# A change to a kernel

A Trainium2 kernel in raw Bass. Each change is traced through the code before it is run; then its result is given, and at the end why.

## The inputs

From the reference program:

~~~python
kernel_name = 'mk_dlrm_tower_d1_rec_r8_baf3f6'
~~~

The reference program's inputs, by name, type and shape:

~~~text
dense_ctx: float32 [512, 16]
ids: int32 [512, 39]
tbl_0: float32 [125000, 16]
tbl_1: float32 [1250, 16]
tbl_2: float32 [125000, 16]
tbl_3: float32 [125000, 16]
tbl_4: float32 [1000, 16]
tbl_5: float32 [1000, 16]
tbl_6: float32 [1000, 16]
tbl_7: float32 [12500, 16]
tbl_8: float32 [125000, 16]
tbl_9: float32 [125000, 16]
tbl_10: float32 [125000, 16]
tbl_11: float32 [1000, 16]
tbl_12: float32 [1250, 16]
tbl_13: float32 [12500, 16]
tbl_14: float32 [125000, 16]
tbl_15: float32 [125000, 16]
tbl_16: float32 [1000, 16]
tbl_17: float32 [1250, 16]
tbl_18: float32 [12500, 16]
tbl_19: float32 [1250, 16]
tbl_20: float32 [1250, 16]
tbl_21: float32 [1250, 16]
tbl_22: float32 [12500, 16]
tbl_23: float32 [125000, 16]
tbl_24: float32 [12500, 16]
tbl_25: float32 [12500, 16]
tbl_26: float32 [1000, 16]
tbl_27: float32 [1250, 16]
tbl_28: float32 [1000, 16]
tbl_29: float32 [12500, 16]
tbl_30: float32 [1000, 16]
tbl_31: float32 [1000, 16]
tbl_32: float32 [125000, 16]
tbl_33: float32 [125000, 16]
tbl_34: float32 [1000, 16]
tbl_35: float32 [1250, 16]
tbl_36: float32 [125000, 16]
tbl_37: float32 [12500, 16]
tbl_38: float32 [12500, 16]
W_top1: float32 [272, 512]
b_top1: float32 [512]
W_top2: float32 [512, 256]
b_top2: float32 [256]
W_top3: float32 [256, 1]
L0_rec_W0: float32 [128, 1521]
L0_rec_W1: float32 [128, 4992]
~~~

## The kernel

This version passes the check below. Parts that the changes do not touch are left out, as marked.

~~~python
from contextlib import ExitStack
import numpy as np
import concourse.bass as bass
from concourse import mybir
F32 = mybir.dt.float32
F32R = mybir.dt.float32r
I32 = mybir.dt.int32
ALU = mybir.AluOpType
ACT = mybir.ActivationFunctionType
P = 128
B, F, D, H = 512, 39, 16, 128
M1, M2, DENSE = 512, 256, 16
TILES = B // P
CB = 512 // D
COLS = P // CB
NG, GB = 4, 8
GF = F + 1
CHUNKS = 6
LEFT = F * (F + 1) // 2 - CHUNKS * P
STEPS = 4
SLOTS = COLS * STEPS
SPLIT = 2 * F
PARTS = 3
PF = F // PARTS
LAST = STEPS - 1
LROWS = 96
def base_fields():
    extra = list(range(LEFT, LEFT + P - 3 * F))
    return [p % 32 for p in range(96)] + [32 + (p % 7) for p in range(21)] + extra
def pair_tables():
    base = base_fields()
# ... lines 32 to 48 left out
            v = came[v]
    left = {v: sorted(out[v] - {v})[0] for v in range(LEFT)}
    rest = {v: sorted(out[v] - ({left[v]} if v in left else set())) for v in range(F)}
    partner = [[rest[base[p]].pop(0) for p in range(P)] for _ in range(CHUNKS)]
    return partner, left
def t_uses(first):
    uses = ([] if first else [("xT", -1)]) + [("eT", q) for q in range(4)] + [("base", 0)]
    for c in range(COLS):
        if c > 0:
            uses.append(("xT", c - 1))
        if c + 1 < COLS:
            uses.append(("base", c + 1))
        if c == 1 and not first:
            uses.append(("zT", 0))
        uses.append(("tr", c))
    return uses
T_FIRST, T_LATER, T_END = t_uses(True), t_uses(False), [("xT", -1), ("zT", 0)]
def count(tile, per_tile, k):
    return k if tile is None else tile * per_tile + (per_tile + k)
def t_count(tile, use, end=False):
    if tile is None:
        return T_FIRST.index(use) + 1
    return tile * len(T_LATER) + (len(T_FIRST) + (T_END if end else T_LATER).index(use) + 1)
def build(nc, ids, dense_t, sel, ident, ones_col, w0a, w0b, w1, wt1, wt2, wt3, b1, b2, tables, out):
    ctx = ExitStack()
    with ctx:
        def sb(name, shape, dt=F32):
            return ctx.enter_context(nc.sbuf_tensor(name, shape, dt))
        def ps(name, shape):
            return ctx.enter_context(nc.psum_tensor(name, shape, F32))
        def sem(name):
            return ctx.enter_context(nc.semaphore(name))
# ... lines 81 to 83 left out
        emb_split = sb("emb_split", [P, SPLIT, D])
        embT = sb("embT", [SPLIT, P, D], F32R)
        sel_r = sb("sel_r", [SPLIT, (CHUNKS + 2) * P], F32R)
        ident_sb = sb("ident_sb", [P, P])
# ... lines 88 to 117 left out
        sel_sb = prod[0:SPLIT, 2, :, :].rearrange("p a n -> p (a n)")
        h1 = prod[:, 0:2, :, :].rearrange("p s a n -> p (s a) n")
        h2 = prod[:, 2, :, :]
        sel_ps = [ps(f"sel_ps{i}", [P, 2, 512]) for i in range(2)]
        x1_ps = ps("x1_ps", [P, 512])
        t_ps = ps("t_ps", [P, 512])
        g_ps = ps("g_ps", [P, 512])
        z_ps = ps("z_ps", [P, 512])
        ids_in = sem("ids_in")
        consts_in = sem("consts_in")
        w1_in = sem("w1_in")
        tower_in = sem("tower_in")
        idx_ready = sem("idx_ready")
        look_up_begun = sem("look_up_begun")
# ... lines 132 to 136 left out
        w1_hi_done = sem("w1_hi_done")
        w1_lo_done = sem("w1_lo_done")
        diag_zero = sem("diag_zero")
        diag_ready = sem("diag_ready")
        emb_hi_done = sem("emb_hi_done")
        emb_lo_done = sem("emb_lo_done")
        t_full = sem("t_full")
        xT_hi_done = sem("xT_hi_done")
        t_free = sem("t_free")
        sel_done = sem("sel_done")
        mult_done = sem("mult_done")
        hi_done = sem("hi_done")
        lo_done = sem("lo_done")
        main_done = sem("main_done")
        x1_taken = sem("x1_taken")
        diag_in = [sem(f"diag_in{i}") for i in range(2)]
        g_done = sem("g_done")
        g_hi_done = sem("g_hi_done")
        g_taken = sem("g_taken")
        z_done = sem("z_done")
        z_part_done = sem("z_part_done")
        z_sum_done = sem("z_sum_done")
# ... lines 159 to 168 left out
        def _(sp):
# ... lines 170 to 173 left out
            sp.dma_start(w0b_sb, w0b).then_inc(consts_in, 16)
            sp.dma_start(ident_sb[:, :], ident).then_inc(consts_in, 16)
            sp.dma_start(ones_sb[:, :], ones_col).then_inc(consts_in, 16)
            for p in range(PARTS):
# ... lines 178 to 188 left out
            def diagonals(tile):
                for c in range(COLS):
                    sp.wait_ge(t_free, t_count(tile, ("tr", c)))
                    for g in range(GB):
                        rows = slice(g * D, (g + 1) * D)
                        sp.dma_start(e_diag[c % 2][rows, :, :, g, 0:F].bitcast(F32),
                                     e_rows[rows, :, :].rearrange("p n (s f) -> p n s f", s=2),
                                     ).then_inc(diag_in[c % 2], 16)
            diagonals(None)
            with sp.Fori(0, TILES - 1) as u:
# ... lines 199 to 203 left out
        def _(pool):
            pool.wait_ge(ids_in, 16)
            def look_up(tile):
                first = 0 if tile is None else (tile + 1) * F
                for p in range(PARTS):
                    if tile is not None:
                        pool.wait_ge(emb_lo_done, tile * PARTS + (p + 1))
                    nc.gpsimd.tensor_copy(idx[:, p * PF:(p + 1) * PF],
                                          ids_sb[:, bass.ds(first + p * PF, PF)]).then_inc(idx_ready, 1)
                    pool.wait_ge(idx_ready, count(tile, PARTS, p + 1))
                    pool.sem_inc(look_up_begun, 1)
                    for f in range(p * PF, (p + 1) * PF):
# ... lines 216 to 223 left out
        def _(pe):
            def selector(c):
                return sel_r[:, c * P:(c + 1) * P]
            def column(c):
                return embT[:, c * CB:(c + 1) * CB, :].rearrange("p b d -> p (b d)")
            def t_turn(tile, use, end=False):
                if tile is not None or use != T_FIRST[0]:
                    pe.wait_ge(t_free, count_before(tile, use, end))
            def count_before(tile, use, end):
                if tile is None:
                    return T_FIRST.index(use)
                return tile * len(T_LATER) + (len(T_FIRST) + (T_END if end else T_LATER).index(use))
            def transpose_emb(tile, q):
                t_turn(tile, ("eT", q))
                if q == 0:
                    pe.wait_ge(emb_lo_done, count(tile, PARTS, PARTS))
                for k in range(4):
                    mm = nc.tensor.transpose(t_ps[0:SPLIT, k * P:(k + 1) * P], emb_split[:, :, 4 * q + k],
                                             ident_sb[:, :])
                mm.then_inc(t_full, 1)
            def base_rows(tile, c):
                t_turn(tile, ("base", c))
                nc.tensor.matmul(t_ps[:, :], selector(0), column(c), start=True, stop=True).then_inc(t_full, 1)
            def emb_rows(tile, c):
                t_turn(tile, ("tr", c))
                for g in range(NG):
                    b0 = c * CB + g * GB
                    mm = nc.tensor.transpose(
                        t_ps[:, g * SPLIT:(g + 1) * SPLIT],
                        embT[:, b0:b0 + GB, :].rearrange("p b d -> p (b d)").bitcast(F32),
                        ident_sb[0:SPLIT, 0:SPLIT])
                mm.then_inc(t_full, 1)
            def transpose_x1(tile, c, end=False):
                t_turn(tile, ("xT", c), end)
                pe.wait_ge(x1_taken, count(tile, COLS, c + 1))
                for g in range(NG):
                    mm = nc.tensor.transpose(t_ps[:, g * P:(g + 1) * P], x1_sb[:, g * P:(g + 1) * P],
                                             ident_sb[:, :])
                mm.then_inc(t_full, 1)
            def partners(tile, n):
                c, s = divmod(n, STEPS)
                if tile is not None or n >= 2:
                    pe.wait_ge(mult_done, count(tile, SLOTS, n - 1))
                if n == 0:
                    pe.wait_ge(t_free, t_count(tile, ("eT", 3)))
                    if tile is None:
                        pe.wait_ge(sel_ready, 1)
                if s < LAST:
                    for a in range(2):
                        mm = nc.tensor.matmul(sel_ps[s % 2][:, a, :], selector(1 + 2 * s + a), column(c),
                                              start=True, stop=True)
                else:
                    mm = nc.tensor.matmul(sel_ps[s % 2][0:LROWS, 0, :], selector(1 + CHUNKS)[:, 0:LROWS],
                                          column(c), start=True, stop=True)
                mm.then_inc(sel_done, 1)
            def main(tile, n):
                c, s = divmod(n, STEPS)
                if tile is None and n == 0:
                    pe.wait_ge(w0_ready, 1)
                if s == 0 and (tile is not None or c > 0):
                    pe.wait_ge(x1_taken, count(tile, COLS, c))
                pe.wait_ge(lo_done, count(tile, SLOTS, n + 1))
                if s < LAST:
                    for a in range(2):
                        k = 2 * s + a
                        hi, lo = prod_hi[:, s, a, :], prod_lo[:, s, a, :]
                        nc.tensor.matmul(x1_ps[:, :], w0_hi[:, k, :], hi, start=(k == 0), stop=False)
                        nc.tensor.matmul(x1_ps[:, :], w0_hi[:, k, :], lo, start=False, stop=False)
                        mm = nc.tensor.matmul(x1_ps[:, :], w0_lo[:, k, :], hi, start=False, stop=False)
                else:
                    mm = nc.tensor.matmul(x1_ps[:, :], w0_hi[0:LROWS, CHUNKS, :], prod_hi[0:LROWS, s, 0, :],
                                          start=False, stop=True)
                mm.then_inc(main_done, 1)
            def gram(tile, c, g, end=False):
                if g == 0:
                    pe.wait_ge(t_free, t_count(tile, ("xT", c), end))
                    if c < 0:
                        pe.wait_ge(diag_in[1], tile * (2 * 16 * GB) + 2 * 16 * GB)
                    else:
                        pe.wait_ge(diag_in[c % 2], count(tile, 2 * 16 * GB, 16 * GB * (c // 2 + 1)))
                if tile is not None or c > 0 or g > 0:
                    pe.wait_ge(g_taken, count(tile, SLOTS, NG * c + g))
                o = g_ps[:, 0:GB * GF]
                e_hi = e_diag[c % 2][:, g, 0, :, :].rearrange("p b f -> p (b f)")
                e_lo = e_diag[c % 2][:, g, 1, :, :].rearrange("p b f -> p (b f)")
                nc.tensor.matmul(o, x1T_hi[:, g, :], e_hi, start=True, stop=False)
                nc.tensor.matmul(o, x1T_hi[:, g, :], e_lo, start=False, stop=False)
                nc.tensor.matmul(o, x1T_lo[:, g, :], e_hi, start=False, stop=True).then_inc(g_done, 1)
            def layer2(tile, j0, j1):
                if j0 == 0:
                    pe.wait_ge(g_taken, count(tile, SLOTS, 0))
                for j in range(j0, j1):
                    w = w1_hl[:, j, :, :].rearrange("p s h -> p (s h)")
                    nc.tensor.matmul(z_ps[:, 0:2 * H], gram_hi[:, j, :], w, start=(j == 0), stop=False)
                    mm = nc.tensor.matmul(z_ps[:, 0:2 * H], gram_lo[:, j, :], w, start=False,
                                          stop=(j == F - 1))
                if j1 == F:
                    mm.then_inc(z_done, 1)
            def transpose_z2(tile, end=False):
                t_turn(tile, ("zT", 0), end)
                pe.wait_ge(z_sum_done, tile + 1)
                nc.tensor.transpose(t_ps[:, 0:P], z2_rows[:, :], ident_sb[:, :]).then_inc(t_full, 1)
            def do_tile(tile):
                later = tile is not None
                if later:
                    transpose_x1(tile, -1)
                    gram(tile, -1, 0)
                    gram(tile, -1, 1)
                transpose_emb(tile, 0)
                if later:
                    gram(tile, -1, 2)
                transpose_emb(tile, 1)
                if later:
                    gram(tile, -1, 3)
                transpose_emb(tile, 2)
                transpose_emb(tile, 3)
                partners(tile, 0)
                base_rows(tile, 0)
                partners(tile, 1)
                if later:
                    layer2(tile, 0, 15)
                for n in range(SLOTS):
                    c, s = divmod(n, STEPS)
                    if s == 3 and c > 0:
                        gram(tile, c - 1, 2)
                    if n + 2 < SLOTS:
                        partners(tile, n + 2)
                    main(tile, n)
                    if c == 0 and later:
                        layer2(tile, 15 + 6 * s, 15 + 6 * (s + 1))
                    if s == 0 and c > 0:
                        transpose_x1(tile, c - 1)
                    if s == 1:
                        if c > 0:
                            gram(tile, c - 1, 0)
                        if c + 1 < COLS:
                            base_rows(tile, c + 1)
                        if c == 1 and later:
                            transpose_z2(tile)
                    if s == 2:
                        if c > 0:
                            gram(tile, c - 1, 1)
                        emb_rows(tile, c)
                    if s == 3 and c > 0:
                        gram(tile, c - 1, 3)
            pe.wait_ge(consts_in, 80)
            do_tile(None)
            pe.wait_ge(w1_lo_done, PARTS)
            with pe.Fori(0, TILES - 1) as u:
                do_tile(u)
            end = TILES - 1
            transpose_x1(end, -1, True)
            for g in range(NG):
                gram(end, -1, g, True)
            layer2(end, 0, F)
            transpose_z2(end, True)
            pe.wait_ge(tower_in, 7 * 16)
            pe.wait_ge(t_free, t_count(end, ("zT", 0), True))
            for m in range(M1 // P):
                o = sel_ps[m // 2][:, m % 2, :]
                cols = slice(m * P, (m + 1) * P)
                nc.tensor.matmul(o, wt1_sb[:, 0, cols], z1T[:, :], start=True, stop=False)
                nc.tensor.matmul(o, wt1_sb[:, 1, cols], z2T[:, :], start=False, stop=False)
                nc.tensor.matmul(o, wt1d_sb[:, cols], denseT[:, :], start=False, stop=True).then_inc(h1_ps_done, 1)
            for m in range(M2 // P):
                o = [x1_ps, g_ps][m]
                for k in range(M1 // P):
                    pe.wait_ge(h1_done, k + 1)
                    mm = nc.tensor.matmul(o[:, :], wt2_sb[:, k, m * P:(m + 1) * P], h1[:, k, :],
                                          start=(k == 0), stop=(k == M1 // P - 1))
                mm.then_inc(h2_ps_done, 1)
            for k in range(M2 // P):
                pe.wait_ge(h2_done, k + 1)
                mm = nc.tensor.matmul(t_ps[0:1, :], wt3_sb[:, k:k + 1], h2[:, k, :],
                                      start=(k == 0), stop=(k == M2 // P - 1))
            mm.then_inc(y_ps_done, 1)
        @block.scalar
        def _(act):
            def copy(o, i):
                return nc.scalar.activation(o, i, ACT.Copy)
            def split_emb(tile):
                for p in range(PARTS):
                    act.wait_ge(looked_up[p], count(tile, 16 * PF, 16 * PF))
                    fields = slice(p * PF, (p + 1) * PF)
                    copy(emb_split[:, fields, :].bitcast(F32R),
                         emb[:, p * PF * D:(p + 1) * PF * D].rearrange("p (f d) -> p f d", d=D),
                         ).then_inc(emb_hi_done, 1)
            def take_embT(tile, q):
                act.wait_ge(t_full, t_count(tile, ("eT", q)))
                copy(embT[:, :, 4 * q:4 * q + 4].rearrange("p b d -> p d b"),
                     t_ps[0:SPLIT, :].rearrange("p (d b) -> p d b", d=4)).then_inc(t_free, 1)
            def take_base(tile, c):
                act.wait_ge(t_full, t_count(tile, ("base", c)))
                if tile is not None or c >= 2:
                    act.wait_ge(mult_done, count(tile, SLOTS, STEPS * (c - 1)))
                copy(base_sb[:, c % 2, :], t_ps[:, :]).then_inc(t_free, 1)
            def take_emb_rows(tile, c):
                act.wait_ge(t_full, t_count(tile, ("tr", c)))
                if tile is not None or c > 0:
                    if c % 2:
                        act.wait_ge(diag_in[0], count(tile, 2 * 16 * GB, 16 * GB * (c // 2 + 1)))
                    else:
                        act.wait_ge(diag_in[1], count(tile, 2 * 16 * GB, 16 * GB * (c // 2)))
                copy(e_rows[:, :, :].rearrange("p n f -> p (n f)"), t_ps[:, 0:NG * SPLIT]).then_inc(t_free, 1)
            def take_x1T(tile, c, end=False):
                act.wait_ge(t_full, t_count(tile, ("xT", c), end))
                copy(x1T_hi[:, :, :].rearrange("p n h -> p (n h)"), t_ps[:, :]).then_inc(xT_hi_done, 1)
            def products_hi(tile, n):
                s = n % STEPS
                act.wait_ge(mult_done, count(tile, SLOTS, n + 1))
                if tile is not None or n >= STEPS:
                    act.wait_ge(main_done, count(tile, SLOTS, n - STEPS + 1))
                if s < LAST:
                    copy(prod_hi[:, s, :, :], prod[:, s, :, :]).then_inc(hi_done, 1)
                else:
                    copy(prod_hi[0:LROWS, s, 0, :], prod[0:LROWS, s, 0, :]).then_inc(hi_done, 1)
            def take_x1(tile, c):
                act.wait_ge(main_done, count(tile, SLOTS, STEPS * (c + 1)))
                copy(x1_sb[:, :], x1_ps[:, :]).then_inc(x1_taken, 1)
            def take_gram(tile, c, g):
                act.wait_ge(g_done, count(tile, SLOTS, NG * c + g + 1))
                if tile is not None and c == 0 and g == 0:
                    act.wait_ge(z_done, tile + 1)
                    act.wait_ge(z1_done, tile + 1)
                b0 = (c % COLS) * CB + g * GB
                copy(gram_hi[:, :, b0:b0 + GB].rearrange("p j b -> p b j"),
                     g_ps[:, 0:GB * GF].rearrange("p (b j) -> p b j", b=GB)).then_inc(g_hi_done, 1)
            def take_z2(tile):
                act.wait_ge(z_done, tile + 1)
                copy(z2_part[:, :], z_ps[:, H:2 * H]).then_inc(z_part_done, 1)
            def do_tile(tile):
                later = tile is not None
                if later:
                    take_x1T(tile, -1)
                    take_gram(tile, -1, 0)
                    take_gram(tile, -1, 1)
                split_emb(tile)
                take_embT(tile, 0)
                if later:
                    take_gram(tile, -1, 2)
                take_embT(tile, 1)
                if later:
                    take_gram(tile, -1, 3)
                take_embT(tile, 2)
                take_embT(tile, 3)
                take_base(tile, 0)
                products_hi(tile, 0)
                for n in range(SLOTS):
                    c, s = divmod(n, STEPS)
                    if s == 3 and c > 0:
                        take_gram(tile, c - 1, 2)
                    if n + 1 < SLOTS:
                        products_hi(tile, n + 1)
                    if s == 0 and c > 0:
                        take_x1T(tile, c - 1)
                    if s == 0 and c == 1 and later:
                        take_z2(tile)
                    if s == 1:
                        if c > 0:
                            take_gram(tile, c - 1, 0)
                        if c + 1 < COLS:
                            take_base(tile, c + 1)
                    if s == 2:
                        if c > 0:
                            take_gram(tile, c - 1, 1)
                        take_emb_rows(tile, c)
                    if s == 3:
                        take_x1(tile, c)
                        if c > 0:
                            take_gram(tile, c - 1, 3)
            act.wait_ge(w0_sum, 1)
            copy(w0_hi[:, :, :].rearrange("p k h -> p (k h)"), w0a_sb).then_inc(w0_hi_done, 1)
            for p in range(PARTS):
                act.wait_ge(w1_in, 16 * (p + 1))
                copy(w1_hl[:, p * PF:(p + 1) * PF, 0, :], w1_raw[:, :, :]).then_inc(w1_hi_done, 1)
            do_tile(None)
            with act.Fori(0, TILES - 1) as u:
                do_tile(u)
            end = TILES - 1
            take_x1T(end, -1, True)
            for g in range(NG):
                take_gram(end, -1, g)
            take_z2(end)
            act.wait_ge(tower_in, 7 * 16)
            for m in range(M1 // P):
                act.wait_ge(h1_ps_done, m + 1)
                nc.scalar.activation(h1[:, m, :], sel_ps[m // 2][:, m % 2, :], ACT.Relu,
                                     bias=b1_sb[:, m:m + 1]).then_inc(h1_done, 1)
            for m in range(M2 // P):
                act.wait_ge(h2_ps_done, m + 1)
                nc.scalar.activation(h2[:, m, :], [x1_ps, g_ps][m][:, :], ACT.Relu,
                                     bias=b2_sb[:, m:m + 1]).then_inc(h2_done, 1)
            act.wait_ge(y_ps_done, 1)
            copy(y_sb[:, :], t_ps[0:1, :]).then_inc(y_done, 1)
        @block.vector
        def _(dve):
            def subtract(o, whole, hi):
                return nc.vector.tensor_tensor(o, whole, hi, ALU.subtract)
            def split_emb(tile):
                for p in range(PARTS):
                    dve.wait_ge(emb_hi_done, count(tile, PARTS, p + 1))
                    subtract(emb_split[:, F + p * PF:F + (p + 1) * PF, :],
                             emb[:, p * PF * D:(p + 1) * PF * D].rearrange("p (f d) -> p f d", d=D),
                             emb_split[:, p * PF:(p + 1) * PF, :]).then_inc(emb_lo_done, 1)
            def multiply(tile, n):
                c, s = divmod(n, STEPS)
                dve.wait_ge(sel_done, count(tile, SLOTS, n + 1))
                if s == 0:
                    dve.wait_ge(t_free, t_count(tile, ("base", c)))
                if tile is not None or n >= STEPS:
                    dve.wait_ge(hi_done, count(tile, SLOTS, n - STEPS + 1))
                if s < LAST:
                    base = base_sb[:, c % 2, :].unsqueeze(1).to_broadcast([P, 2, 512])
                    nc.vector.tensor_tensor(prod[:, s, :, :], sel_ps[s % 2][:, :, :], base,
                                            ALU.mult).then_inc(mult_done, 1)
                else:
                    nc.vector.tensor_tensor(prod[0:LROWS, s, 0, :], sel_ps[s % 2][0:LROWS, 0, :],
                                            base_sb[0:LROWS, c % 2, :], ALU.mult).then_inc(mult_done, 1)
            def products_lo(tile, n):
                s = n % STEPS
                dve.wait_ge(hi_done, count(tile, SLOTS, n + 1))
                if tile is not None or n >= STEPS:
                    dve.wait_ge(main_done, count(tile, SLOTS, n - STEPS + 1))
                if s < LAST:
                    subtract(prod_lo[:, s, :, :], prod[:, s, :, :],
                             prod_hi[:, s, :, :].bitcast(F32)).then_inc(lo_done, 1)
                else:
                    subtract(prod_hi[32:64, s, 0, :], prod[32:64, s, 0, :],
                             prod_hi[32:64, s, 0, :].bitcast(F32)).then_inc(lo_done, 1)
            def take_x1T(tile, c):
                dve.wait_ge(xT_hi_done, count(tile, COLS, c + 1))
                subtract(x1T_lo[:, :, :].rearrange("p n h -> p (n h)"), t_ps[:, :],
                         x1T_hi[:, :, :].rearrange("p n h -> p (n h)").bitcast(F32)).then_inc(t_free, 1)
            def take_gram(tile, c, g):
                dve.wait_ge(g_hi_done, count(tile, SLOTS, NG * c + g + 1))
                b0 = (c % COLS) * CB + g * GB
                subtract(gram_lo[:, :, b0:b0 + GB].rearrange("p j b -> p b j"),
                         g_ps[:, 0:GB * GF].rearrange("p (b j) -> p b j", b=GB),
                         gram_hi[:, :, b0:b0 + GB].rearrange("p j b -> p b j").bitcast(F32),
                         ).then_inc(g_taken, 1)
            def sum_z2(tile):
                dve.wait_ge(z_part_done, tile + 1)
                nc.vector.tensor_tensor(z2_rows[:, :], z_ps[:, 0:H], z2_part[:, :],
                                        ALU.add).then_inc(z_sum_done, 1)
            def take_z1(tile):
                dve.wait_ge(g_taken, count(tile, SLOTS, 0))
                nc.vector.tensor_tensor(z1T[:, bass.ds(tile * P, P)], gram_hi[:, F, :].bitcast(F32),
                                        gram_lo[:, F, :].bitcast(F32), ALU.add).then_inc(z1_done, 1)
            def take_z2T(tile, end=False):
                dve.wait_ge(t_full, t_count(tile, ("zT", 0), end))
                nc.vector.tensor_copy(z2T[:, bass.ds(tile * P, P)], t_ps[:, 0:P]).then_inc(t_free, 1)
            def do_tile(tile):
                later = tile is not None
                if later:
                    take_x1T(tile, -1)
                    take_gram(tile, -1, 0)
                    take_gram(tile, -1, 1)
                split_emb(tile)
                if later:
                    take_gram(tile, -1, 2)
                    take_gram(tile, -1, 3)
                multiply(tile, 0)
                multiply(tile, 1)
                products_lo(tile, 0)
                for n in range(SLOTS):
                    c, s = divmod(n, STEPS)
                    if s == 3 and c > 0:
                        take_gram(tile, c - 1, 2)
                    if n + 2 < SLOTS:
                        multiply(tile, n + 2)
                    if n + 1 < SLOTS:
                        products_lo(tile, n + 1)
                    if s == 0 and c > 0:
                        take_x1T(tile, c - 1)
                    if s == 0 and c == 1 and later:
                        sum_z2(tile)
                        take_z1(tile)
                    if s == 1:
                        if c > 0:
                            take_gram(tile, c - 1, 0)
                        if c == 1 and later:
                            take_z2T(tile)
                    if s == 2 and c > 0:
                        take_gram(tile, c - 1, 1)
                    if s == 3 and c > 0:
                        take_gram(tile, c - 1, 3)
            for i in range(2):
                nc.vector.memset(e_diag[i][:, :, :, :, :].bitcast(F32), 0.0).then_inc(diag_zero, 1)
            dve.wait_ge(consts_in, 80)
            nc.vector.tensor_copy(sel_r[:, :], sel_sb).then_inc(sel_ready, 1)
            nc.vector.tensor_tensor(w0a_sb, w0a_sb, w0b_sb, ALU.add).then_inc(w0_sum, 1)
# ... lines 615 to 627 left out
                subtract(w1_hl[:, p * PF:(p + 1) * PF, 1, :], w1_raw[:, :, :],
                         w1_hl[:, p * PF:(p + 1) * PF, 0, :].bitcast(F32)).then_inc(w1_lo_done, 1)
            do_tile(None)
            with dve.Fori(0, TILES - 1) as u:
                do_tile(u)
            end = TILES - 1
            take_x1T(end, -1)
            for g in range(NG):
                take_gram(end, -1, g)
            take_z1(end)
            sum_z2(end)
            take_z2T(end, True)
def kernel(**inputs):
# ... lines 641 to 643 left out
    base = base_fields()
# ... lines 645 to 681 left out
    aps = {n: nc.dram_tensor(f"{n}_dram", a.shape, mybir.dt.from_np(a.dtype), kind="ExternalInput").ap()
           for n, a in arrays.items()}
    out = nc.dram_tensor("y_dram", (1, B), F32, kind="ExternalOutput").ap()
# ... lines 685 to 689 left out
~~~

## The check

Each version is built for the chip and then run in the instruction-level simulator with its race detector on. The run must end, and the outputs must be finite and agree with the reference within bounds. A version can fail by a data race, a semaphore race, a deadlock, NaN or inf, wrong values, a read of memory that it has not written, or a refusal by the build. The simulator fills memory that was never written with NaN and refuses most reads of bytes that still belong to an earlier tile.

## Change 1, to the kernel above

~~~diff
--- before.py
+++ after.py
@@ -52,7 +52,7 @@
     partner = [[rest[base[p]].pop(0) for p in range(P)] for _ in range(CHUNKS)]
     return partner, left
 def t_uses(first):
-    uses = ([] if first else [("xT", -1)]) + [("eT", q) for q in range(4)] + [("base", 0)]
+    uses = [("base", 0)] + ([] if first else [("xT", -1)])
     for c in range(COLS):
         if c > 0:
             uses.append(("xT", c - 1))
@@ -121,8 +121,8 @@
         sel_ps = [ps(f"sel_ps{i}", [P, 2, 512]) for i in range(2)]
         x1_ps = ps("x1_ps", [P, 512])
         t_ps = ps("t_ps", [P, 512])
-        g_ps = ps("g_ps", [P, 512])
-        z_ps = ps("z_ps", [P, 512])
+        gz_ps = [ps(f"gz_ps{i}", [P, 512]) for i in range(2)]
+        z_ps = gz_ps[1]
         ids_in = sem("ids_in")
         consts_in = sem("consts_in")
         w1_in = sem("w1_in")
@@ -140,6 +140,8 @@
         diag_ready = sem("diag_ready")
         emb_hi_done = sem("emb_hi_done")
         emb_lo_done = sem("emb_lo_done")
+        emb_turned = sem("emb_turned")
+        embT_done = sem("embT_done")
         t_full = sem("t_full")
         xT_hi_done = sem("xT_hi_done")
         t_free = sem("t_free")
@@ -234,13 +236,14 @@
                     return T_FIRST.index(use)
                 return tile * len(T_LATER) + (len(T_FIRST) + (T_END if end else T_LATER).index(use))
             def transpose_emb(tile, q):
-                t_turn(tile, ("eT", q))
                 if q == 0:
                     pe.wait_ge(emb_lo_done, count(tile, PARTS, PARTS))
-                for k in range(4):
-                    mm = nc.tensor.transpose(t_ps[0:SPLIT, k * P:(k + 1) * P], emb_split[:, :, 4 * q + k],
-                                             ident_sb[:, :])
-                mm.then_inc(t_full, 1)
+                if tile is not None:
+                    pe.wait_ge(mult_done, count(tile, SLOTS, q - 1))
+                for k in range(8):
+                    mm = nc.tensor.transpose(sel_ps[q][0:SPLIT, k // 4, (k % 4) * P:(k % 4 + 1) * P],
+                                             emb_split[:, :, 8 * q + k], ident_sb[:, :])
+                mm.then_inc(emb_turned, 1)
             def base_rows(tile, c):
                 t_turn(tile, ("base", c))
                 nc.tensor.matmul(t_ps[:, :], selector(0), column(c), start=True, stop=True).then_inc(t_full, 1)
@@ -262,10 +265,10 @@
                 mm.then_inc(t_full, 1)
             def partners(tile, n):
                 c, s = divmod(n, STEPS)
-                if tile is not None or n >= 2:
+                if n >= 2:
                     pe.wait_ge(mult_done, count(tile, SLOTS, n - 1))
                 if n == 0:
-                    pe.wait_ge(t_free, t_count(tile, ("eT", 3)))
+                    pe.wait_ge(embT_done, count(tile, 2, 2))
                     if tile is None:
                         pe.wait_ge(sel_ready, 1)
                 if s < LAST:
@@ -296,14 +299,19 @@
                 mm.then_inc(main_done, 1)
             def gram(tile, c, g, end=False):
                 if g == 0:
-                    pe.wait_ge(t_free, t_count(tile, ("xT", c), end))
+                    if c == -2:
+                        pe.wait_ge(t_free, t_count_of_column_2(tile))
+                    else:
+                        pe.wait_ge(t_free, t_count(tile, ("xT", c), end))
                     if c < 0:
-                        pe.wait_ge(diag_in[1], tile * (2 * 16 * GB) + 2 * 16 * GB)
+                        pe.wait_ge(diag_in[c % 2], tile * (2 * 16 * GB) + 2 * 16 * GB)
                     else:
                         pe.wait_ge(diag_in[c % 2], count(tile, 2 * 16 * GB, 16 * GB * (c // 2 + 1)))
-                if tile is not None or c > 0 or g > 0:
-                    pe.wait_ge(g_taken, count(tile, SLOTS, NG * c + g))
-                o = g_ps[:, 0:GB * GF]
+                if tile is not None or c > 0 or g > 1:
+                    pe.wait_ge(g_taken, count(tile, SLOTS, NG * c + g - 1))
+                if tile is not None and (c, g) == (0, 1):
+                    pe.wait_ge(z_sum_done, tile + 1)
+                o = gz_ps[g % 2][:, 0:GB * GF]
                 e_hi = e_diag[c % 2][:, g, 0, :, :].rearrange("p b f -> p (b f)")
                 e_lo = e_diag[c % 2][:, g, 1, :, :].rearrange("p b f -> p (b f)")
                 nc.tensor.matmul(o, x1T_hi[:, g, :], e_hi, start=True, stop=False)
@@ -319,52 +327,64 @@
                                           stop=(j == F - 1))
                 if j1 == F:
                     mm.then_inc(z_done, 1)
+            def t_count_of_column_2(tile):
+                return tile * len(T_LATER) + (T_FIRST.index(("xT", 2)) + 1)
             def transpose_z2(tile, end=False):
                 t_turn(tile, ("zT", 0), end)
                 pe.wait_ge(z_sum_done, tile + 1)
                 nc.tensor.transpose(t_ps[:, 0:P], z2_rows[:, :], ident_sb[:, :]).then_inc(t_full, 1)
             def do_tile(tile):
                 later = tile is not None
-                if later:
-                    transpose_x1(tile, -1)
-                    gram(tile, -1, 0)
-                    gram(tile, -1, 1)
                 transpose_emb(tile, 0)
                 if later:
-                    gram(tile, -1, 2)
+                    gram(tile, -2, 0)
                 transpose_emb(tile, 1)
                 if later:
-                    gram(tile, -1, 3)
-                transpose_emb(tile, 2)
-                transpose_emb(tile, 3)
+                    gram(tile, -2, 1)
+                    main(tile, -2)
+                    gram(tile, -2, 2)
+                    main(tile, -1)
                 partners(tile, 0)
                 base_rows(tile, 0)
+                if later:
+                    gram(tile, -2, 3)
                 partners(tile, 1)
                 if later:
-                    layer2(tile, 0, 15)
-                for n in range(SLOTS):
+                    transpose_x1(tile, -1)
+                for n in range(SLOTS - 2):
                     c, s = divmod(n, STEPS)
-                    if s == 3 and c > 0:
-                        gram(tile, c - 1, 2)
-                    if n + 2 < SLOTS:
-                        partners(tile, n + 2)
+                    partners(tile, n + 2)
                     main(tile, n)
                     if c == 0 and later:
-                        layer2(tile, 15 + 6 * s, 15 + 6 * (s + 1))
+                        if s < 2:
+                            if s == 1:
+                                base_rows(tile, 1)
+                            gram(tile, -1, 2 * s)
+                            gram(tile, -1, 2 * s + 1)
+                        if s == 2:
+                            emb_rows(tile, 0)
+                            layer2(tile, 0, F // 3)
+                        if s == 3:
+                            layer2(tile, F // 3, 2 * F // 3)
+                        continue
                     if s == 0 and c > 0:
                         transpose_x1(tile, c - 1)
+                        if c == 1 and later:
+                            layer2(tile, 2 * F // 3, F)
                     if s == 1:
-                        if c > 0:
-                            gram(tile, c - 1, 0)
                         if c + 1 < COLS:
                             base_rows(tile, c + 1)
+                        else:
+                            emb_rows(tile, c)
                         if c == 1 and later:
                             transpose_z2(tile)
                     if s == 2:
                         if c > 0:
+                            gram(tile, c - 1, 0)
                             gram(tile, c - 1, 1)
                         emb_rows(tile, c)
                     if s == 3 and c > 0:
+                        gram(tile, c - 1, 2)
                         gram(tile, c - 1, 3)
             pe.wait_ge(consts_in, 80)
             do_tile(None)
@@ -372,6 +392,10 @@
             with pe.Fori(0, TILES - 1) as u:
                 do_tile(u)
             end = TILES - 1
+            for g in range(NG):
+                gram(end, -2, g, True)
+                if g in (1, 2):
+                    main(end, g - 3)
             transpose_x1(end, -1, True)
             for g in range(NG):
                 gram(end, -1, g, True)
@@ -386,7 +410,7 @@
                 nc.tensor.matmul(o, wt1_sb[:, 1, cols], z2T[:, :], start=False, stop=False)
                 nc.tensor.matmul(o, wt1d_sb[:, cols], denseT[:, :], start=False, stop=True).then_inc(h1_ps_done, 1)
             for m in range(M2 // P):
-                o = [x1_ps, g_ps][m]
+                o = [x1_ps, gz_ps[0]][m]
                 for k in range(M1 // P):
                     pe.wait_ge(h1_done, k + 1)
                     mm = nc.tensor.matmul(o[:, :], wt2_sb[:, k, m * P:(m + 1) * P], h1[:, k, :],
@@ -409,9 +433,9 @@
                          emb[:, p * PF * D:(p + 1) * PF * D].rearrange("p (f d) -> p f d", d=D),
                          ).then_inc(emb_hi_done, 1)
             def take_embT(tile, q):
-                act.wait_ge(t_full, t_count(tile, ("eT", q)))
-                copy(embT[:, :, 4 * q:4 * q + 4].rearrange("p b d -> p d b"),
-                     t_ps[0:SPLIT, :].rearrange("p (d b) -> p d b", d=4)).then_inc(t_free, 1)
+                act.wait_ge(emb_turned, count(tile, 2, q + 1))
+                copy(embT[:, :, 8 * q:8 * q + 8].rearrange("p b d -> p d b"),
+                     sel_ps[q][0:SPLIT, :, :].rearrange("p a (d b) -> p (a d) b", d=4)).then_inc(embT_done, 1)
             def take_base(tile, c):
                 act.wait_ge(t_full, t_count(tile, ("base", c)))
                 if tile is not None or c >= 2:
@@ -447,49 +471,56 @@
                     act.wait_ge(z1_done, tile + 1)
                 b0 = (c % COLS) * CB + g * GB
                 copy(gram_hi[:, :, b0:b0 + GB].rearrange("p j b -> p b j"),
-                     g_ps[:, 0:GB * GF].rearrange("p (b j) -> p b j", b=GB)).then_inc(g_hi_done, 1)
+                     gz_ps[g % 2][:, 0:GB * GF].rearrange("p (b j) -> p b j", b=GB)).then_inc(g_hi_done, 1)
             def take_z2(tile):
                 act.wait_ge(z_done, tile + 1)
                 copy(z2_part[:, :], z_ps[:, H:2 * H]).then_inc(z_part_done, 1)
             def do_tile(tile):
                 later = tile is not None
+                split_emb(tile)
+                if later:
+                    products_hi(tile, -1)
+                take_embT(tile, 0)
+                if later:
+                    take_gram(tile, -2, 0)
+                take_embT(tile, 1)
+                if later:
+                    take_gram(tile, -2, 1)
+                    take_gram(tile, -2, 2)
+                take_base(tile, 0)
+                if later:
+                    take_x1(tile, -1)
+                    take_gram(tile, -2, 3)
+                products_hi(tile, 0)
                 if later:
                     take_x1T(tile, -1)
-                    take_gram(tile, -1, 0)
-                    take_gram(tile, -1, 1)
-                split_emb(tile)
-                take_embT(tile, 0)
-                if later:
-                    take_gram(tile, -1, 2)
-                take_embT(tile, 1)
-                if later:
-                    take_gram(tile, -1, 3)
-                take_embT(tile, 2)
-                take_embT(tile, 3)
-                take_base(tile, 0)
-                products_hi(tile, 0)
-                for n in range(SLOTS):
+                for n in range(SLOTS - 2):
                     c, s = divmod(n, STEPS)
-                    if s == 3 and c > 0:
-                        take_gram(tile, c - 1, 2)
-                    if n + 1 < SLOTS:
-                        products_hi(tile, n + 1)
+                    products_hi(tile, n + 1)
+                    if c == 0 and later and s < 2:
+                        if s == 1:
+                            take_base(tile, 1)
+                        take_gram(tile, -1, 2 * s)
+                        take_gram(tile, -1, 2 * s + 1)
+                        continue
                     if s == 0 and c > 0:
                         take_x1T(tile, c - 1)
-                    if s == 0 and c == 1 and later:
-                        take_z2(tile)
+                        if c == 1 and later:
+                            take_z2(tile)
                     if s == 1:
+                        if c + 1 < COLS:
+                            take_base(tile, c + 1)
+                        else:
+                            take_emb_rows(tile, c)
+                    if s == 2:
                         if c > 0:
                             take_gram(tile, c - 1, 0)
-                        if c + 1 < COLS:
-                            take_base(tile, c + 1)
-                    if s == 2:
-                        if c > 0:
                             take_gram(tile, c - 1, 1)
                         take_emb_rows(tile, c)
                     if s == 3:
                         take_x1(tile, c)
                         if c > 0:
+                            take_gram(tile, c - 1, 2)
                             take_gram(tile, c - 1, 3)
             act.wait_ge(w0_sum, 1)
             copy(w0_hi[:, :, :].rearrange("p k h -> p (k h)"), w0a_sb).then_inc(w0_hi_done, 1)
@@ -500,6 +531,10 @@
             with act.Fori(0, TILES - 1) as u:
                 do_tile(u)
             end = TILES - 1
+            products_hi(end, -1)
+            for g in range(NG):
+                take_gram(end, -2, g)
+            take_x1(end, -1)
             take_x1T(end, -1, True)
             for g in range(NG):
                 take_gram(end, -1, g)
@@ -511,7 +546,7 @@
                                      bias=b1_sb[:, m:m + 1]).then_inc(h1_done, 1)
             for m in range(M2 // P):
                 act.wait_ge(h2_ps_done, m + 1)
-                nc.scalar.activation(h2[:, m, :], [x1_ps, g_ps][m][:, :], ACT.Relu,
+                nc.scalar.activation(h2[:, m, :], [x1_ps, gz_ps[0]][m][:, :], ACT.Relu,
                                      bias=b2_sb[:, m:m + 1]).then_inc(h2_done, 1)
             act.wait_ge(y_ps_done, 1)
             copy(y_sb[:, :], t_ps[0:1, :]).then_inc(y_done, 1)
@@ -558,7 +593,7 @@
                 dve.wait_ge(g_hi_done, count(tile, SLOTS, NG * c + g + 1))
                 b0 = (c % COLS) * CB + g * GB
                 subtract(gram_lo[:, :, b0:b0 + GB].rearrange("p j b -> p b j"),
-                         g_ps[:, 0:GB * GF].rearrange("p (b j) -> p b j", b=GB),
+                         gz_ps[g % 2][:, 0:GB * GF].rearrange("p (b j) -> p b j", b=GB),
                          gram_hi[:, :, b0:b0 + GB].rearrange("p j b -> p b j").bitcast(F32),
                          ).then_inc(g_taken, 1)
             def sum_z2(tile):
@@ -574,38 +609,38 @@
                 nc.vector.tensor_copy(z2T[:, bass.ds(tile * P, P)], t_ps[:, 0:P]).then_inc(t_free, 1)
             def do_tile(tile):
                 later = tile is not None
-                if later:
-                    take_x1T(tile, -1)
-                    take_gram(tile, -1, 0)
-                    take_gram(tile, -1, 1)
                 split_emb(tile)
                 if later:
-                    take_gram(tile, -1, 2)
-                    take_gram(tile, -1, 3)
+                    products_lo(tile, -1)
+                    take_gram(tile, -2, 0)
+                    take_gram(tile, -2, 1)
+                    take_gram(tile, -2, 2)
                 multiply(tile, 0)
                 multiply(tile, 1)
+                if later:
+                    take_gram(tile, -2, 3)
                 products_lo(tile, 0)
-                for n in range(SLOTS):
+                if later:
+                    take_x1T(tile, -1)
+                for n in range(SLOTS - 2):
                     c, s = divmod(n, STEPS)
+                    multiply(tile, n + 2)
+                    products_lo(tile, n + 1)
+                    if c == 0 and later and s < 2:
+                        take_gram(tile, -1, 2 * s)
+                        take_gram(tile, -1, 2 * s + 1)
+                    if s == 0 and c > 0:
+                        take_x1T(tile, c - 1)
+                        if c == 1 and later:
+                            sum_z2(tile)
+                            take_z1(tile)
+                    if s == 1 and c == 1 and later:
+                        take_z2T(tile)
+                    if s == 2 and c > 0:
+                        take_gram(tile, c - 1, 0)
+                        take_gram(tile, c - 1, 1)
                     if s == 3 and c > 0:
                         take_gram(tile, c - 1, 2)
-                    if n + 2 < SLOTS:
-                        multiply(tile, n + 2)
-                    if n + 1 < SLOTS:
-                        products_lo(tile, n + 1)
-                    if s == 0 and c > 0:
-                        take_x1T(tile, c - 1)
-                    if s == 0 and c == 1 and later:
-                        sum_z2(tile)
-                        take_z1(tile)
-                    if s == 1:
-                        if c > 0:
-                            take_gram(tile, c - 1, 0)
-                        if c == 1 and later:
-                            take_z2T(tile)
-                    if s == 2 and c > 0:
-                        take_gram(tile, c - 1, 1)
-                    if s == 3 and c > 0:
                         take_gram(tile, c - 1, 3)
             for i in range(2):
                 nc.vector.memset(e_diag[i][:, :, :, :, :].bitcast(F32), 0.0).then_inc(diag_zero, 1)
@@ -631,6 +666,9 @@
             with dve.Fori(0, TILES - 1) as u:
                 do_tile(u)
             end = TILES - 1
+            products_lo(end, -1)
+            for g in range(NG):
+                take_gram(end, -2, g)
             take_x1T(end, -1)
             for g in range(NG):
                 take_gram(end, -1, g)
~~~

### Trace

1. Diff in order.
- `t_uses`: the four `eT` uses go; `base 0` is first, then `xT -1`.
- PSUM: `g_ps`, `z_ps` become `gz_ps[0..1]`, with `z_ps = gz_ps[1]`.
- Semaphores `emb_turned`, `embT_done`.
- `transpose_emb`: two groups of 8 into `sel_ps[q]`. `partners`: waits changed.
- `gram`: c = -2, two banks, `z_sum_done` wait.
- PE `do_tile`: 14 loop slots; mains 14 and 15 and the column 2 grams move to the next tile. PE tail and h2 bank.
- ACT: `take_embT`, `take_gram`, `do_tile`, tail, h2 read.
- DVE: `take_gram`, `do_tile`, tail.

2. Constants: CB = 32, COLS = 4, SLOTS = 16, `Fori` runs u = 0..2, end = 3. PSUM needs 4 banks for `sel_ps`, plus x1, t and two gz: 8 of 8. It fits.

3. Does the order of `t_ps` uses match the lists? T_FIRST is base0, base1, tr0, xT0, base2, tr1, xT1, base3, tr2, xT2, tr3 (11). PE with tile None: base0; n=1 base1; n=2 tr0; n=4 xT0; n=5 base2; n=6 tr1; n=8 xT1; n=9 base3; n=10 tr2; n=12 xT2; n=13 tr3 through the new `else`. Equal.
T_LATER is base0, xT-1, base1, tr0, xT0, base2, zT0, tr1, xT1, base3, tr2, xT2, tr3 (13). PE later: base0, `transpose_x1(tile, -1)`, n=1 base1, n=2 tr0, n=4 xT0, n=5 base2 and zT, n=6 tr1, and so on. Equal. ACT and DVE take each once, n=13 included. Each turn waits for the previous free, so the ACT and DVE increments of `t_free` cannot overtake one another.

4. `t_count_of_column_2`: T_FIRST.index(xT 2) = 9, so u=0 waits 10, the first tile's xT2. For u=1, 13+10 = 23; xT2 in tile 0 counts 11+11+1 = 23. For end=3, 49, while tile 2's xT2 is 26+11+12 = 49. Exact.

5. `transpose_emb`, u=0: q=0 waits `mult_done` 15, so slot 14, the last reader of `sel_ps[0]`, is done; q=1 waits 16 for slot 15 in `sel_ps[1]`. DVE issues multiply 15 at n=13 of the previous pass, so both arrive. The source is [128, 78], the output [78, 128], `k // 4` picks the bank. `take_embT` views "p (a d) b"; a steps 512 and d steps 128, times 4 is 512, so the merge is regular. The output is [78, 8, 128] as well. ACT may read PSUM, and the two-bank span is readable by one instruction according to the Trainium skill's page of advanced engine details.

6. Can `take_embT` overwrite `embT` while old matmuls read it? The last readers are partners 15 and emb_rows 3 at n=13, before the transposes on PE. The Trainium skill's TensorE page says matmuls finish in program order, so `emb_turned` covers them. New readers follow `pe.wait_ge(embT_done, count(tile, 2, 2))`. That same wait releases both `sel_ps` for partners 0 and 1, which lost their `mult_done` wait. `emb_split` is rewritten by ACT only after it waited for both `emb_turned` counts.

7. Deferred mains. main(u,-2): divmod gives (-1, 2), k = 4, 5, no start; needs lo_done 15 at u=0, supplied at n=13. main(-1): s = 3, stop True, needs lo_done 16. `products_hi(-1)` needs mult_done 16 and main_done 12, slot 3's previous use being main 11. `products_lo(-1)` then needs hi_done 16. Nothing else touches `x1_ps` between main 13 and these. main(0) waits x1_taken 4, raised by `take_x1(-1)` after main_done 16.
multiply 0 waits hi_done 13, and `products_hi(0)` main_done 13, `products_hi(2)` 15: each is the previous user of its slot.

8. `x1_sb` and `x1T`. `take_x1(-1)` rewrites `x1_sb` after ACT took xT2 at n=12. `take_x1T(-1)` rewrites `x1T_hi` after ACT's `take_gram(-2, 3)`, which waits for all four column 2 grams. Column 0 at n=4 follows `take_gram(-1, 3)` at n=1. Column 2's x1T at n=12 follows gram(1,3) at n=11. DVE's `x1T_lo` sits behind `xT_hi_done`. No overlap.

9. `e_diag`. gram(-2) waits `diag_in[0]` at u*256+256, both DMA groups of 128. Could SP refill `e_diag[0]` too early? SP waits for tr0, issued at n=2 after gram(-2,3) and completed after it. `e_diag[1]` is refilled after tr1 at n=6, while gram(-1,3) is at n=1; tr2 at n=10 follows gram(0,3) at n=7; tr3 at n=13 follows gram(1,3) at n=11. All ordered.

10. Two gram banks. Gram number k waits `g_taken` of k-1, so k-2, the last user of its bank, is fully read. For None (0,1) there was no user; (0,2) waits 1. At u=0, gram(-2,0) waits 7, with 8 taken by the first tile. ACT reads k+1 in one bank while DVE reads k in the other, so no collision on a bank.

11. `z_ps` shares `gz_ps[1]`. The PSUM page of the Trainium skill warns that a start clears bits over the whole bank, so does any odd gram fall into the group? `layer2` begins at n=2 after `g_taken` 16(u+1), which includes gram(-1,3). It runs 0..13, 13..26, 26..39 by n=4. The next odd gram is (0,1) at n=6, behind `pe.wait_ge(z_sum_done, tile + 1)`. gram(0,0) uses the other bank. ACT copies z's upper half, then DVE reads behind `z_part_done`. No collision or lost sum.

12. `gram_hi` of columns 2 and 3 is rewritten in the next pass, after that pass's earlier z_done and z1_done waits of `take_gram(0,0)`. Column index -2 % 4 = 2 gives batches 64..95, correct. `take_z1` waits 16(u+1), so all columns are complete.

13. Deadlock, u=0 start. PE: transposes 0, gram(-2,0), transposes 1, gram(-2,1), main(-2), gram(-2,2), main(-1), partners 0, base0, gram(-2,3), partners 1, xT-1. ACT: split, hi(-1), embT0, gram, embT1, two grams, base0, x1, gram, hi(0), x1T. DVE: split, lo(-1), three grams, multiply 0, 1, gram, lo(0), x1T. hi(-1) depends only on the past; gram(-2,2) needs only (-2,0) taken; base0 needs main(-1), fed by lo(-1). gram(-2,3) needs (-2,1). multiply 0 needs base0, taken before hi(0). No cycle.
n=0: gram(-1,0) and (-1,1) follow main 0 on PE, hi 1 on ACT, lo 1 on DVE. n=1: base1 precedes the grams on PE and ACT alike.
n=5..6: transpose_z2 needs base2 taken (ACT n=5) and z_sum (DVE n=4); DVE's `take_z2T` follows lo 6, whose hi 6 comes before base2 on ACT. tr1 at n=6 then has its turn.
n=13: partners 15 needs mult 14, main 13 needs lo 14, both supplied.

14. Tail. PE: gram(-2,0), (-2,1), main(-2), gram(-2,2), main(-1), gram(-2,3), xT. ACT begins with hi(-1), DVE with lo(-1). `take_x1` follows four grams; PE reaches main(-1) without x1_taken. T_END is unchanged: xT turn waits 50 at end=3, all earlier frees. h2 uses `gz_ps[0]` after all grams are taken; h1 uses `sel_ps` after every multiply.

15. SP's lines 199 to 203, look_up's end, and DVE's 615 to 627 are left out; the printed `diagonals` takes its count from `t_count` and needs no edit.

16. Forecast: the riskiest new access is layer 2's accumulation in the bank shared with odd grams, closed by the full `g_taken` wait before it and `z_sum_done` after. The counts across the tile boundary agree, so the change is expected to pass.

Verdict before the run: it passes the check (chance of passing: 88 in 100).

### Result

The version passed the check.

## Why change 1 passed

A near version read memory that it had not written, or went out of bounds:

~~~text
RuntimeError: Attempt to read data for sbuf tensor embT (id: 10) accessed memory that's partially uninitialized
~~~

From that version to this one:

~~~diff
--- before.py
+++ after.py
@@ -345,6 +345,6 @@
                     gram(tile, -2, 2)
                     main(tile, -1)
+                partners(tile, 0)
                 base_rows(tile, 0)
-                partners(tile, 0)
                 if later:
                     gram(tile, -2, 3)
~~~

The weak point is the first reader of `embT`. The old `base_rows(tile, 0)` was covered by its turn on `t_ps`: with four `eT` uses ahead of it in `t_uses`, it waited for `t_free` to count all four copies into `embT`. The change removes those uses and makes `base 0` the first entry. For tile None, `t_turn` then skips the wait entirely, because `use != T_FIRST[0]` is false. For a later tile the turn waits only on earlier `t_ps` uses, which do not cover the new copies.

What remains is `pe.wait_ge(embT_done, count(tile, 2, 2))` in `partners` at n = 0. PE executes `partners(tile, 0)` before `base_rows(tile, 0)`, so this wait also covers the base matmul.

The near version swaps these two calls. On tile None its base matmul has no wait for ACT's copies, and `column(0)` reads `embT` while part of it is unwritten, as the message says. The message names the tensor but not the reader; `base_rows` is the likely one. In later tiles the same order would race with the second copy, q = 1; the first is already ordered by the `g_taken` wait of `gram(tile, -2, 2)`, since ACT runs `take_embT(tile, 0)` before `take_gram(tile, -2, 0)`. This was not run.

The rule comes from the code: a read of what another engine wrote needs a wait that covers the write earlier in its own engine's stream, and here one call relies on another call's wait.

On a chip. No chip run of this version is shown, and a pass in the simulator leaves that open.

The trace in hindsight. The forecast was right. Step 6 decided it: it cites the `embT_done` wait for new readers, and step 13 lists "partners 0, base0" in that order. It did not say that `base_rows` has no wait of its own for `embT`. Step 12 is false in "after that pass's earlier z_done and z1_done waits of `take_gram(0,0)`": in a pass, `take_gram(tile, -2, 0)` runs before `take_gram(tile, 0, 0)`, so the protecting waits are those of the preceding pass. The pass result settles for the simulator the doubt about unprinted lines in step 15.

To carry over. When a change moves a producer off a shared turn counter, find each reader that the old turn protected, and check that a wait on the new semaphore precedes it in its own engine's order, the first tile with its skipped waits included.
